# First version of a hand-synchronised kernel: bidirectional Mamba block, layer norms and a top-2 mixture of experts, software-pipelined over 8 batches

A Trainium2 kernel in raw Bass, reviewed for correctness before it was run.

## The reference

~~~python
import numpy as np
import jax
import jax.numpy as jnp
def _softmax(x, axis=-1):
    return jax.nn.softmax(x, axis=axis)
def _gelu(x):
    return jax.nn.gelu(x, approximate=True)
def _silu(x):
    return jax.nn.silu(x)
def _sigmoid(x):
    return jax.nn.sigmoid(x)
def _layernorm(x, axis=-1, eps=1e-05):
    m = jnp.mean(x, axis=axis, keepdims=True)
    v = jnp.var(x, axis=axis, keepdims=True)
    return (x - m) / jnp.sqrt(v + eps)
def _scatter_add(tgt, idx, src, axis=0):
    return tgt.at[idx].add(src)
def _segment_sum(src, seg, n):
    return jax.ops.segment_sum(src, seg, n)
kernel_name = 'mk_sandwich_d1_jaxref_r4_9d045a'
def setup_inputs(seed: int=0):
    np.random.seed(seed)
    _w = jnp.asarray
    def _L0_attn_setup():
        import jax, jax.numpy as jnp
        import numpy as np
        D_MODEL = 256
        ED = 512
        N = 16
        DT_RANK = 64
        K = 4
        B_SZ = 4
        L = 128
        def _causal_depthwise_conv(u, w, b):
            xc = jnp.transpose(u, (0, 2, 1))
            xc = jax.lax.conv_general_dilated(xc, w, window_strides=(1,), padding=[(K - 1, 0)], feature_group_count=ED, dimension_numbers=('NCH', 'OIH', 'NCH'))
            xc = xc + b[None, :, None]
            return jnp.transpose(xc, (0, 2, 1))
        def _ssm_branch(xz_half, z, conv_w, conv_b, Wx, Wdt, b_dt, A_log, Dp):
            x = jax.nn.silu(_causal_depthwise_conv(xz_half, conv_w, conv_b))
            dbc = x @ Wx.T
            delta = dbc[..., :DT_RANK]
            Bm = dbc[..., DT_RANK:DT_RANK + N]
            Cm = dbc[..., DT_RANK + N:]
            delta = jax.nn.softplus(delta @ Wdt.T + b_dt)
            A = -jnp.exp(A_log)
            dA = jnp.exp(delta[..., None] * A)
            bx = delta[..., None] * Bm[:, :, None, :] * x[..., None]
            dA_t = jnp.transpose(dA, (1, 0, 2, 3))
            bx_t = jnp.transpose(bx, (1, 0, 2, 3))
            c_t = jnp.transpose(Cm, (1, 0, 2))
            h0 = jnp.zeros((x.shape[0], ED, N), dtype=x.dtype)
            def step(h, inp):
                dAi, bxi, ci = inp
                h = dAi * h + bxi
                return (h, jnp.einsum('ben,bn->be', h, ci))
            _, ys = jax.lax.scan(step, h0, (dA_t, bx_t, c_t))
            y = jnp.transpose(ys, (1, 0, 2)) + Dp * x
            return y * jax.nn.silu(z)
        def _mamba_block(x, W_in, conv_w, conv_b, Wx, Wdt, b_dt, A_log, Dp, conv_w_b, conv_b_b, Wx_b, Wdt_b, b_dt_b, A_log_b, Dp_b, W_out):
            xz = x @ W_in.T
            xf, zf = (xz[..., :ED], xz[..., ED:])
            y = _ssm_branch(xf, zf, conv_w, conv_b, Wx, Wdt, b_dt, A_log, Dp)
            xz_r = xz[:, ::-1, :]
            xb, zb = (xz_r[..., :ED], xz_r[..., ED:])
            y_b = _ssm_branch(xb, zb, conv_w_b, conv_b_b, Wx_b, Wdt_b, b_dt_b, A_log_b, Dp_b)
            y = (y + y_b[:, ::-1, :]) * 0.5
            return y @ W_out.T
        key = jax.random.key(seed)
        ks = jax.random.split(key, 20)
        s = lambda k, shp, sc: jax.random.normal(k, shp, dtype=jnp.float32) * sc
        dt = jnp.exp(jax.random.uniform(ks[15], (ED,)) * (np.log(0.1) - np.log(0.001)) + np.log(0.001))
        dt = jnp.clip(dt, 0.0001, None)
        inv_dt = dt + jnp.log(-jnp.expm1(-dt))
        A_init = jnp.log(jnp.tile(jnp.arange(1, N + 1, dtype=jnp.float32), (ED, 1)))
        return {'x': s(ks[0], (B_SZ, L, D_MODEL), 1.0), 'W_in': s(ks[1], (2 * ED, D_MODEL), D_MODEL ** (-0.5)), 'conv_w': s(ks[2], (ED, 1, K), K ** (-0.5)), 'conv_b': s(ks[3], (ED,), 0.02), 'Wx': s(ks[4], (DT_RANK + 2 * N, ED), ED ** (-0.5)), 'Wdt': jax.random.uniform(ks[5], (ED, DT_RANK), minval=-DT_RANK ** (-0.5), maxval=DT_RANK ** (-0.5)), 'b_dt': inv_dt, 'A_log': A_init, 'Dp': jnp.ones((ED,), dtype=jnp.float32), 'conv_w_b': s(ks[6], (ED, 1, K), K ** (-0.5)), 'conv_b_b': s(ks[7], (ED,), 0.02), 'Wx_b': s(ks[8], (DT_RANK + 2 * N, ED), ED ** (-0.5)), 'Wdt_b': jax.random.uniform(ks[9], (ED, DT_RANK), minval=-DT_RANK ** (-0.5), maxval=DT_RANK ** (-0.5)), 'b_dt_b': inv_dt, 'A_log_b': A_init, 'Dp_b': jnp.ones((ED,), dtype=jnp.float32), 'W_out': s(ks[10], (D_MODEL, ED), ED ** (-0.5))}
    _L0_attn_in = _L0_attn_setup()
    def _L0_ffn_setup():
        import jax, jax.numpy as jnp
        import numpy as np
        D = 256
        H = 512
        E = 8
        TOP_K = 2
        N_SHARED = 1
        B, S = (2, 256)
        key = jax.random.key(seed)
        ks = jax.random.split(key, 12)
        sc = 0.02
        return {'hidden': jax.random.normal(ks[0], (B, S, D), jnp.float32), 'router_w': jax.random.normal(ks[1], (D, E), jnp.float32) * sc, 'router_b': jnp.zeros((E,), jnp.float32), 'sw1': jax.random.normal(ks[2], (D, H), jnp.float32) * sc, 'sb1': jnp.zeros((H,), jnp.float32), 'sw2': jax.random.normal(ks[3], (H, D), jnp.float32) * sc, 'sb2': jnp.zeros((D,), jnp.float32), 'rw1': jax.random.normal(ks[4], (E, D, H), jnp.float32) * sc, 'rb1': jnp.zeros((E, H), jnp.float32), 'rw2': jax.random.normal(ks[5], (E, H, D), jnp.float32) * sc, 'rb2': jnp.zeros((E, D), jnp.float32)}
    _L0_ffn_in = _L0_ffn_setup()
    _d = {'L0_attn_x': _L0_attn_in['x'], 'L0_attn_W_in': _L0_attn_in['W_in'], 'L0_attn_conv_w': _L0_attn_in['conv_w'], 'L0_attn_conv_b': _L0_attn_in['conv_b'], 'L0_attn_Wx': _L0_attn_in['Wx'], 'L0_attn_Wdt': _L0_attn_in['Wdt'], 'L0_attn_b_dt': _L0_attn_in['b_dt'], 'L0_attn_A_log': _L0_attn_in['A_log'], 'L0_attn_Dp': _L0_attn_in['Dp'], 'L0_attn_conv_w_b': _L0_attn_in['conv_w_b'], 'L0_attn_conv_b_b': _L0_attn_in['conv_b_b'], 'L0_attn_Wx_b': _L0_attn_in['Wx_b'], 'L0_attn_Wdt_b': _L0_attn_in['Wdt_b'], 'L0_attn_b_dt_b': _L0_attn_in['b_dt_b'], 'L0_attn_A_log_b': _L0_attn_in['A_log_b'], 'L0_attn_Dp_b': _L0_attn_in['Dp_b'], 'L0_attn_W_out': _L0_attn_in['W_out'], 'L0_ffn_router_w': _L0_ffn_in['router_w'], 'L0_ffn_router_b': _L0_ffn_in['router_b'], 'L0_ffn_sw1': _L0_ffn_in['sw1'], 'L0_ffn_sb1': _L0_ffn_in['sb1'], 'L0_ffn_sw2': _L0_ffn_in['sw2'], 'L0_ffn_sb2': _L0_ffn_in['sb2'], 'L0_ffn_rw1': _L0_ffn_in['rw1'], 'L0_ffn_rb1': _L0_ffn_in['rb1'], 'L0_ffn_rw2': _L0_ffn_in['rw2'], 'L0_ffn_rb2': _L0_ffn_in['rb2']}
    _x0 = _d['L0_attn_x']
    _d['L0_attn_x'] = jax.random.normal(jax.random.fold_in(jax.random.key(seed), 1), (8, 1024, 256), dtype=_x0.dtype)
    del _x0
    return _d
def reference(L0_attn_x, L0_attn_W_in, L0_attn_conv_w, L0_attn_conv_b, L0_attn_Wx, L0_attn_Wdt, L0_attn_b_dt, L0_attn_A_log, L0_attn_Dp, L0_attn_conv_w_b, L0_attn_conv_b_b, L0_attn_Wx_b, L0_attn_Wdt_b, L0_attn_b_dt_b, L0_attn_A_log_b, L0_attn_Dp_b, L0_attn_W_out, L0_ffn_router_w, L0_ffn_router_b, L0_ffn_sw1, L0_ffn_sb1, L0_ffn_sw2, L0_ffn_sb2, L0_ffn_rw1, L0_ffn_rb1, L0_ffn_rw2, L0_ffn_rb2):
    def _L0_attn_ref(x, W_in, conv_w, conv_b, Wx, Wdt, b_dt, A_log, Dp, conv_w_b, conv_b_b, Wx_b, Wdt_b, b_dt_b, A_log_b, Dp_b, W_out):
        import jax, jax.numpy as jnp
        import numpy as np
        D_MODEL = 256
        ED = 512
        N = 16
        DT_RANK = 64
        K = 4
        B_SZ = 4
        L = 128
        def _causal_depthwise_conv(u, w, b):
            xc = jnp.transpose(u, (0, 2, 1))
            xc = jax.lax.conv_general_dilated(xc, w, window_strides=(1,), padding=[(K - 1, 0)], feature_group_count=ED, dimension_numbers=('NCH', 'OIH', 'NCH'))
            xc = xc + b[None, :, None]
            return jnp.transpose(xc, (0, 2, 1))
        def _ssm_branch(xz_half, z, conv_w, conv_b, Wx, Wdt, b_dt, A_log, Dp):
            x = jax.nn.silu(_causal_depthwise_conv(xz_half, conv_w, conv_b))
            dbc = x @ Wx.T
            delta = dbc[..., :DT_RANK]
            Bm = dbc[..., DT_RANK:DT_RANK + N]
            Cm = dbc[..., DT_RANK + N:]
            delta = jax.nn.softplus(delta @ Wdt.T + b_dt)
            A = -jnp.exp(A_log)
            dA = jnp.exp(delta[..., None] * A)
            bx = delta[..., None] * Bm[:, :, None, :] * x[..., None]
            dA_t = jnp.transpose(dA, (1, 0, 2, 3))
            bx_t = jnp.transpose(bx, (1, 0, 2, 3))
            c_t = jnp.transpose(Cm, (1, 0, 2))
            h0 = jnp.zeros((x.shape[0], ED, N), dtype=x.dtype)
            def step(h, inp):
                dAi, bxi, ci = inp
                h = dAi * h + bxi
                return (h, jnp.einsum('ben,bn->be', h, ci))
            _, ys = jax.lax.scan(step, h0, (dA_t, bx_t, c_t))
            y = jnp.transpose(ys, (1, 0, 2)) + Dp * x
            return y * jax.nn.silu(z)
        def _mamba_block(x, W_in, conv_w, conv_b, Wx, Wdt, b_dt, A_log, Dp, conv_w_b, conv_b_b, Wx_b, Wdt_b, b_dt_b, A_log_b, Dp_b, W_out):
            xz = x @ W_in.T
            xf, zf = (xz[..., :ED], xz[..., ED:])
            y = _ssm_branch(xf, zf, conv_w, conv_b, Wx, Wdt, b_dt, A_log, Dp)
            xz_r = xz[:, ::-1, :]
            xb, zb = (xz_r[..., :ED], xz_r[..., ED:])
            y_b = _ssm_branch(xb, zb, conv_w_b, conv_b_b, Wx_b, Wdt_b, b_dt_b, A_log_b, Dp_b)
            y = (y + y_b[:, ::-1, :]) * 0.5
            return y @ W_out.T
        return _mamba_block(x, W_in, conv_w, conv_b, Wx, Wdt, b_dt, A_log, Dp, conv_w_b, conv_b_b, Wx_b, Wdt_b, b_dt_b, A_log_b, Dp_b, W_out)
    def _L0_ffn_ref(hidden, router_w, router_b, sw1, sb1, sw2, sb2, rw1, rb1, rw2, rb2):
        import jax, jax.numpy as jnp
        import numpy as np
        D = 256
        H = 512
        E = 8
        TOP_K = 2
        N_SHARED = 1
        B, S = (2, 256)
        b, s, d = hidden.shape
        T = b * s
        flat = hidden.reshape(T, d)
        router_logits = flat @ router_w + router_b
        router_probs = jax.nn.softmax(router_logits, axis=-1)
        topk_probs, topk_idx = jax.lax.top_k(router_probs, TOP_K)
        weights = jnp.zeros_like(router_probs).at[jnp.arange(T)[:, None], topk_idx].add(topk_probs)
        sh = jax.nn.gelu(flat @ sw1 + sb1, approximate=False)
        shared_out = (sh @ sw2 + sb2) / N_SHARED
        h1 = jax.nn.gelu(jnp.einsum('td,edh->teh', flat, rw1) + rb1[None], approximate=False)
        expert_out = jnp.einsum('teh,ehd->ted', h1, rw2) + rb2[None]
        mixed = jnp.einsum('ted,te->td', expert_out, weights)
        return (shared_out + mixed).reshape(b, s, d)
    x = L0_attn_x
    x = x + _layernorm(_L0_attn_ref(_layernorm(x, axis=-1), L0_attn_W_in, L0_attn_conv_w, L0_attn_conv_b, L0_attn_Wx, L0_attn_Wdt, L0_attn_b_dt, L0_attn_A_log, L0_attn_Dp, L0_attn_conv_w_b, L0_attn_conv_b_b, L0_attn_Wx_b, L0_attn_Wdt_b, L0_attn_b_dt_b, L0_attn_A_log_b, L0_attn_Dp_b, L0_attn_W_out), axis=-1)
    x = x + _layernorm(_L0_ffn_ref(_layernorm(x, axis=-1), L0_ffn_router_w, L0_ffn_router_b, L0_ffn_sw1, L0_ffn_sb1, L0_ffn_sw2, L0_ffn_sb2, L0_ffn_rw1, L0_ffn_rb1, L0_ffn_rw2, L0_ffn_rb2), axis=-1)
    return x
_drawn_inputs = setup_inputs
def setup_inputs(seed=0):
    import zlib
    import numpy as np
    out = dict(_drawn_inputs(seed))
    spreads = {'L0_attn_Dp': (1.0, 0.2),
     'L0_attn_Dp_b': (1.0, 0.2),
     'L0_ffn_router_b': (0.0, 0.1),
     'L0_ffn_sb1': (0.0, 0.1),
     'L0_ffn_sb2': (0.0, 0.1),
     'L0_ffn_rb1': (0.0, 0.296),
     'L0_ffn_rb2': (0.0, 0.1)}
    factors = {'L0_attn_conv_b': 4.337,
     'L0_attn_Wdt': 3.019,
     'L0_attn_conv_b_b': 3.928,
     'L0_attn_Wdt_b': 3.069}
    for name, (base, spread) in spreads.items():
        noise = np.random.default_rng([zlib.crc32(name.encode()), seed]).standard_normal(out[name].shape)
        drawn = base * np.exp(spread * noise) if base else spread * noise
        out[name] = jnp.asarray(drawn.astype(out[name].dtype))
    for name, factor in factors.items():
        out[name] = (out[name] * factor).astype(out[name].dtype)
    return out
~~~

## The kernel

A first version; none has passed the check yet.

The kernel computes the whole layer in one program. It runs 16 scan windows (8 batches, two directions), each of 64 state-by-channel units, with ACT producing the decays in PSUM, Pool the drives, DVE the scans and C-weighted sums, and PE the transposes. Projections, convolution, gating, routing and experts are generators whose steps are woven between scan units. `Mark` and `Lane` record each producer's semaphore count and emit only the waits an engine has not yet made.

~~~python
from contextlib import ExitStack
import concourse.bass as bass
from concourse import mybir
F32 = mybir.dt.float32
ALU = mybir.AluOpType
ACT = mybir.ActivationFunctionType
AX_X = mybir.AxisListType.X
P = 128
BANK = 512
TAPS = 4
EPS = 1e-5
TOP_K = 2
CHAN_CONV_W, CHAN_CONV_B, CHAN_B_DT, CHAN_D, CHAN_A = 0, 4, 5, 6, 7
class Mark:
    def __init__(self, nc, ctx, name, step=1):
        self.sem = ctx.enter_context(nc.semaphore(name))
        self.step = step
        self.count = 0
    def on(self, instruction):
        self.count += self.step
        instruction.then_inc(self.sem, self.step)
        return (self, self.count)
class Lane:
    def __init__(self, engine):
        self.e = engine
        self.seen = {}
    def need(self, *marks):
        for m in marks:
            if m is None:
                continue
            mark, count = m
            if self.seen.get(mark, 0) < count:
                self.e.wait_ge(mark.sem, count)
                self.seen[mark] = count
def mamba_moe(nc, x, w_in_t, chan, wx_t, wdt_t, w_out_t, router_w, router_b, w1, b1_t, w2, b2, out):
    NB, L, D = x.shape
    ED = w_out_t.shape[0]
    DTR = wdt_t.shape[1]
    NP = wx_t.shape[2]
    N = (NP - DTR) // 2
    NX = w1.shape[0]
    E = router_w.shape[1]
    H = w1.shape[2]
    NCH = chan.shape[1] // 2
    DC, EC, HC, TB, NH = D // P, ED // P, H // P, L // P, L // BANK
    QB = BANK // P
    assert ED == BANK and H == BANK and L % BANK == 0 and D % P == 0
    PAD = TAPS
    XZW = L + 2 * PAD
    UNITS = N * EC
    NW = 2 * NB
    LOOKAHEAD = 2
    JIT_LEAD = 3
    ctx = ExitStack()
    with ctx:
        def sb(name, shape):
            return ctx.enter_context(nc.sbuf_tensor(name, shape, F32))
        def mark(name, step=1):
            return Mark(nc, ctx, name, step)
        w_in_sb = sb("w_in_sb", [P, DC, 2 * ED])
        wx_sb = sb("wx_sb", [P, 2, EC, NP])
        wdt_sb = sb("wdt_sb", [DTR, 2, ED])
        w_out_sb = sb("w_out_sb", [P, EC, D])
        chan_sb = sb("chan_sb", [P, EC, 2 * NCH])
        neg_a = sb("neg_a", [P, EC, 2, N])
        diag_d = sb("diag_d", [P, 2, EC, P])
        ident = sb("ident", [P, P])
        router_sb = sb("router_sb", [P, DC, E])
        router_b_sb = sb("router_b_sb", [P, E])
        b1_sb = sb("b1_sb", [P, HC, NX])
        b2_sb = sb("b2_sb", [NX, D])
        rank = sb("rank", [P, TB, E])
        minus_half = sb("minus_half", [P, TB])
        expert_w = sb("expert_w", [P, 3, DC * H])
        xu = sb("xu", [P, 2, EC, L])
        delta = sb("delta", [P, EC, L])
        sp_tmp = sb("sp_tmp", [P, L])
        h = sb("h", [P, 2, EC, L])
        b_row = sb("b_row", [P, 2, L])
        drive = sb("drive", [P, 2, L])
        y = sb("y", [P, TB, ED])
        xn_t = sb("xn_t", [P, DC, L])
        dbc = sb("dbc", [NP, L])
        c_col = sb("c_col", [P, 2, TB, N])
        xn2_t = sb("xn2_t", [P, DC, L])
        acc = sb("acc", [P, TB, D])
        work = sb("work", [P, QB * ED + 7 * ED])
        stats = sb("stats", [P, TB, 6])
        mv = sb("mv", [P, TB, 2])
        rstd = sb("rstd", [P, TB])
        logits = sb("logits", [P, TB, E])
        sel1 = sb("sel1", [P, TB, E])
        sel2 = sb("sel2", [P, TB, E])
        cand = sb("cand", [P, TB, E])
        peak = sb("peak", [P, TB])
        mix = sb("mix", [P, TB, NX])
        tokens = work[:, 0:TB * D].rearrange("p (b d) -> p b d", b=TB)
        xz_pad = work[:, TB * D:TB * D + 2 * XZW].rearrange("p (s t) -> p s t", s=2)
        dx_stage = work[:, TB * D + 2 * XZW:TB * D + 2 * XZW + 2 * ED].rearrange("p (s e) -> p s e", s=2)
        z_quad = work[:, 0:QB * ED].rearrange("p (b e) -> p b e", b=QB)
        g_tile = work[:, QB * ED:QB * ED + 6 * ED].rearrange("p (s k e) -> p s k e", s=2, k=3)
        yg_t = work[:, QB * ED + 6 * ED:QB * ED + 7 * ED].rearrange("p (c t) -> p c t", c=EC)
        h1 = work[:, 0:2 * HC * BANK].rearrange("p (g m t) -> p g m t", g=2, m=HC)
        mix_t = work[0:NX, 2 * HC * BANK:2 * HC * BANK + L]
        decay = [ctx.enter_context(nc.psum_tensor(f"decay{i}", [P, L], F32)) for i in range(2)]
        h_t = [ctx.enter_context(nc.psum_tensor(f"h_t{i}", [P, ED], F32)) for i in range(2)]
        side = [ctx.enter_context(nc.psum_tensor(f"side{i}", [P, BANK], F32)) for i in range(2)]
        b_dram = nc.dram_tensor("b_dram", [2, N, L], F32, kind="Internal").ap()
        xn_dram = nc.dram_tensor("xn_dram", [2, P, DC * L], F32, kind="Internal").ap()
        dx_dram = nc.dram_tensor("dx_dram", [2, 2, L, ED], F32, kind="Internal").ap()
        y_dram = nc.dram_tensor("y_dram", [L, ED], F32, kind="Internal").ap()
        x1_dram = nc.dram_tensor("x1_dram", [P, TB * D], F32, kind="Internal").ap()
        pe, dve, act, pool, sp = (Lane(e) for e in (nc.tensor, nc.vector, nc.scalar, nc.gpsimd, nc.sync))
        m_const = mark("m_const", 16)
        m_ident = mark("m_ident")
        m_neg_a = mark("m_neg_a")
        m_setup = mark("m_setup")
        m_setup_pool = mark("m_setup_pool")
        m_decay = mark("m_decay")
        m_drive = mark("m_drive")
        m_scan = mark("m_scan")
        m_turn = mark("m_turn")
        m_y = mark("m_y")
        m_dt_mm = mark("m_dt_mm")
        m_dt_act = mark("m_dt_act")
        m_delta = mark("m_delta")
        m_u = mark("m_u")
        m_brow = [mark(f"m_brow{i}", 16) for i in range(2)]
        m_bdram = mark("m_bdram", 16)
        m_ydump = [mark(f"m_ydump{i}", 16) for i in range(TB)]
        m_side_mm = mark("m_side_mm")
        m_side_act = mark("m_side_act")
        m_side_dve = mark("m_side_dve")
        m_side_pool = mark("m_side_pool")
        m_tok = mark("m_tok", 16)
        m_xnst = mark("m_xnst", 16)
        m_xnld = mark("m_xnld", 16)
        m_dxst = [mark(f"m_dxst{i}", 16) for i in range(2)]
        m_gld = [[mark(f"m_gld{i}{k}", 16) for k in range(3)] for i in range(2)]
        m_x1st = mark("m_x1st", 16)
        m_x1ld = mark("m_x1ld", 16)
        m_ew = [mark(f"m_ew{i}", 16) for i in range(3)]
        m_out = mark("m_out", 16)
        loads = [
            (w_in_sb[:, :, :], w_in_t.rearrange("(c p) e -> p c e", p=P)),
            (chan_sb[:, :, :], chan.rearrange("(c p) k -> p c k", p=P)),
            (wx_sb[:, 0, :, :], wx_t[0].rearrange("(c p) k -> p c k", p=P)),
            (wx_sb[:, 1, :, :], wx_t[1].rearrange("(c p) k -> p c k", p=P)),
            (wdt_sb[:, 0, :], wdt_t[0]),
            (wdt_sb[:, 1, :], wdt_t[1]),
            (w_out_sb[:, :, :], w_out_t.rearrange("(c p) d -> p c d", p=P)),
            (router_sb[:, :, :], router_w.rearrange("(c p) e -> p c e", p=P)),
            (router_b_sb[:, :], router_b.rearrange("(a e) -> a e", a=1).to_broadcast([P, E])),
            (b1_sb[:, :, :], b1_t.rearrange("(m p) x -> p m x", p=P)),
            (b2_sb[:, :], b2),
        ]
        for dst, src in loads:
            consts = m_const.on(sp.e.dma_start(dst, src))
        pool.need(m_ident.on(pool.e.memset(ident[:, :], 0.0)))
        ident_ready = m_ident.on(pool.e.affine_select(
            out=ident[:, :], in_=ident[:, :], compare_op=ALU.not_equal, fill=1.0, base=0,
            pattern=[[-1, P]], channel_multiplier=1))
        half_ready = m_setup_pool.on(pool.e.memset(minus_half[:, :], -0.5))
        for e in range(E):
            rank_ready = m_setup_pool.on(pool.e.memset(rank[:, :, e:e + 1], float(E - e)))
        ones_ready = m_setup_pool.on(pool.e.memset(mix[:, :, E:NX], 1.0))
        dve.need(consts, ident_ready)
        for d in range(2):
            for c in range(EC):
                k = d * NCH + CHAN_D
                diag_ready = m_setup.on(dve.e.tensor_scalar(
                    diag_d[:, d, c, :], ident[:, :], chan_sb[:, c, k:k + 1], None, ALU.mult))
        act.e.preload_act_table_set("natural_log_exp_and_others")
        act.need(consts)
        for d in range(2):
            k = d * NCH + CHAN_A
            ea = m_neg_a.on(act.e.activation(neg_a[:, :, d, :], chan_sb[:, :, k:k + N], ACT.Exp))
        act.need(ea)
        neg_a_ready = m_neg_a.on(act.e.mul(neg_a[:, :, :, :], neg_a[:, :, :, :], -1.0))
        def chan_col(d, c, k):
            return chan_sb[:, c, d * NCH + k:d * NCH + k + 1]
        bank_free = [None, None]
        bank_held = [False, False]
        bank_next = [0]
        def take_bank():
            i = bank_next[0] % 2
            if bank_held[i]:
                i = 1 - i
            assert not bank_held[i]
            bank_next[0] = i + 1
            bank_held[i] = True
            pe.need(bank_free[i])
            return i
        def give_bank(i, token):
            bank_free[i] = token
            bank_held[i] = False
        def products(dst, pairs, m):
            for i, (lhs, rhs) in enumerate(pairs):
                last = pe.e.matmul(dst, lhs, rhs, start=(i == 0), stop=(i == len(pairs) - 1))
            return m.on(last)
        def turns(items, m):
            for dst, src in items:
                k = src.shape[0]
                last = pe.e.transpose(dst, src, ident[0:k, 0:k])
            return m.on(last)
        decay_done, drive_done, scan_done = {}, {}, {}
        turn_done, y_done = {}, {}
        delta_ready, u_ready, x_ready, x_read = {}, {}, {}, {}
        dbc_ready, dbc_read, c_ready, b_stored, b_row_ready = {}, {}, {}, {}, {}
        y_dumped, y_loaded = {}, {}
        xn_ready, xn_stored, xn_loaded = {}, {}, {}
        dx_stored, dx_loaded = {}, {}
        xn_t_read = [None]
        work_read = []
        acc_read = [None]
        xn2_read = [None]
        x1_loaded = [None]
        x1_stored = [None]
        mix_read = [None]
        def hand_over(*marks):
            work_read[:] = [m for m in marks if m is not None]
        def start_window_chunk(w, c):
            b, d = divmod(w, 2)
            prev_last = (w * UNITS) - EC + c
            for s in range(NH):
                i = take_bank()
                pe.need(dbc_ready[w])
                mm = products(side[i][:, :], [(wdt_sb[:, d, c * P:(c + 1) * P],
                                               dbc[0:DTR, s * BANK:(s + 1) * BANK])], m_dt_mm)
                act.need(mm, decay_done.get(prev_last))
                pre = m_dt_act.on(act.e.activation(delta[:, c, s * BANK:(s + 1) * BANK], side[i][:, :],
                                                   ACT.Identity, bias=chan_col(d, c, CHAN_B_DT)))
                give_bank(i, pre)
            dbc_read[w] = mm
            act.need(pre, delta_ready.get("tmp"))
            tmp = m_dt_act.on(act.e.activation(sp_tmp[:, :], delta[:, c, :], ACT.Abs))
            act.need(tmp)
            tmp = m_dt_act.on(act.e.activation(sp_tmp[:, :], sp_tmp[:, :], ACT.Exp, scale=-1.0))
            act.need(tmp)
            tmp = m_dt_act.on(act.e.activation(sp_tmp[:, :], sp_tmp[:, :], ACT.Ln, bias=1.0))
            dve.need(tmp)
            delta_ready[w, c] = delta_ready["tmp"] = m_delta.on(dve.e.scalar_tensor_tensor(
                out=delta[:, c, :], in0=delta[:, c, :], scalar=0.0, in1=sp_tmp[:, :],
                op0=ALU.max, op1=ALU.add))
            pool.need(delta_ready[w, c], x_ready[w], x_read[w])
            u_ready[w, c] = m_u.on(pool.e.tensor_tensor(xu[:, d, c, :], xu[:, d, c, :], delta[:, c, :], ALU.mult))
        def load_b_row(gn):
            w, n = divmod(gn, N)
            sp.need(b_stored[w], drive_done.get((gn - 2) * EC + EC - 1))
            b_row_ready[gn] = m_brow[gn % 2].on(sp.e.dma_start(
                b_row[:, gn % 2, :], b_dram[w % 2, n:n + 1, :].to_broadcast([P, L])))
        def feed_unit(k):
            gn, c = divmod(k, EC)
            w, n = divmod(gn, N)
            d = w % 2
            act.need(neg_a_ready, delta_ready[w, c], scan_done.get(k - 2))
            decay_done[k] = m_decay.on(act.e.activation(decay[k % 2][:, :], delta[:, c, :], ACT.Exp,
                                                        scale=neg_a[:, c, d, n:n + 1]))
            pool.need(u_ready[w, c], b_row_ready[gn], scan_done.get(k - 2))
            drive_done[k] = m_drive.on(pool.e.tensor_tensor(drive[:, k % 2, :], xu[:, d, c, :],
                                                            b_row[:, gn % 2, :], ALU.mult))
        def scan_unit(k):
            gn, c = divmod(k, EC)
            d = (gn // N) % 2
            dve.need(decay_done[k], drive_done[k], turn_done.get((gn - 2) * TB + TB - 1))
            o, a, v = h[:, gn % 2, c, :], decay[k % 2][:, :], drive[:, k % 2, :]
            if d:
                o, a, v = h[:, gn % 2, c, ::-1], decay[k % 2][:, ::-1], drive[:, k % 2, ::-1]
            scan_done[k] = m_scan.on(dve.e.tensor_tensor_scan(o, a, v, 0.0, ALU.mult, ALU.add))
        def turn_tile(i):
            gn, tb = divmod(i, TB)
            pe.need(ident_ready, scan_done[gn * EC + EC - 1], y_done.get(i - 2))
            turn_done[i] = turns([(h_t[i % 2][:, c * P:(c + 1) * P],
                                   h[:, gn % 2, c, tb * P:(tb + 1) * P]) for c in range(EC)], m_turn)
        def sum_tile(i):
            gn, tb = divmod(i, TB)
            w, n = divmod(gn, N)
            b, d = divmod(w, 2)
            c_n = c_col[:, w % 2, tb, n:n + 1]
            if d == 0 and n == 0:
                dve.need(turn_done[i], c_ready[w], y_dumped.get((b - 1, tb)))
                y_done[i] = m_y.on(dve.e.tensor_scalar(y[:, tb, :], h_t[i % 2][:, :], c_n, None, ALU.mult))
            else:
                dve.need(turn_done[i], c_ready[w], y_done[i - TB])
                y_done[i] = m_y.on(dve.e.scalar_tensor_tensor(
                    out=y[:, tb, :], in0=h_t[i % 2][:, :], scalar=c_n, in1=y[:, tb, :],
                    op0=ALU.mult, op1=ALU.add))
            if d == 1 and n == N - 1:
                sp.need(y_done[i], y_loaded.get((b - 1, tb)))
                y_dumped[b, tb] = m_ydump[tb].on(sp.e.dma_start(y_dram[tb * P:(tb + 1) * P, :], y[:, tb, :]))
        def norm_tokens(src, dst, token):
            dve.need(token, norm_free[0])
            for tb in range(TB):
                st = m_side_dve.on(dve.e.bn_stats(stats[:, tb, :], src[:, tb, :]))
            yield 0.0
            dve.need(st)
            for tb in range(TB):
                st = m_side_dve.on(dve.e.bn_aggr(mv[:, tb, :], stats[:, tb, :]))
            dve.need(st)
            st = m_side_dve.on(dve.e.tensor_scalar(rstd[:, :], mv[:, :, 1], EPS, None, ALU.add))
            pool.need(st, half_ready)
            r = m_side_pool.on(pool.e.tensor_tensor(rstd[:, :], rstd[:, :], minus_half[:, :], ALU.pow))
            yield 0.0
            yield 0.0
            dve.need(r)
            for tb in range(TB):
                st = m_side_dve.on(dve.e.tensor_scalar(dst[:, tb, :], src[:, tb, :], mv[:, tb, 0:1],
                                                       rstd[:, tb:tb + 1], ALU.subtract, ALU.mult))
                if tb == TB // 2:
                    yield 0.0
            norm_free[0] = st
            normed[0] = st
        norm_free, normed = [None], [None]
        def turn_tokens(src, dst, token, dst_free):
            pe.need(token, ident_ready)
            for c in range(DC):
                for s in range(NH):
                    i = take_bank()
                    t = turns([(side[i][:, q * P:(q + 1) * P], src[:, s * QB + q, c * P:(c + 1) * P])
                               for q in range(QB)], m_side_mm)
                    yield 0.5
                    act.need(t, dst_free)
                    e = m_side_act.on(act.e.copy(dst[:, c, s * BANK:(s + 1) * BANK], side[i][:, :]))
                    give_bank(i, e)
            turned[0] = (t, e)
        turned = [None]
        def prepare(w):
            b, d = divmod(w, 2)
            busy = tuple(work_read)
            if d == 0:
                sp.need(*busy)
                t = m_tok.on(sp.e.dma_start(tokens[:, :, :], x[b].rearrange("(b p) d -> p b d", p=P)))
                yield 0.0
                yield from norm_tokens(tokens, tokens, t)
                yield from turn_tokens(tokens, xn_t, normed[0], xn_t_read[0])
                tokens_turned, xn_ready[b] = turned[0]
                sp.need(xn_ready[b], xn_loaded.get(b - 2))
                xn_stored[b] = m_xnst.on(sp.e.dma_start(xn_dram[b % 2], xn_t[:, :, :].rearrange("p c t -> p (c t)")))
            pool.need(*busy)
            pool.e.memset(xz_pad[:, :, 0:PAD], 0.0)
            pads = m_side_pool.on(pool.e.memset(xz_pad[:, :, PAD + L:XZW], 0.0))
            xz_read = [None, None]
            buffer_free = drive_done.get((w - 1) * UNITS - 1)
            pe.need(consts)
            for c in range(EC):
                zb = xz_pad[:, c % 2, :]
                for s in range(NH):
                    i = take_bank()
                    pe.need(xn_ready[b])
                    mm = products(side[i][:, :], [(w_in_sb[:, k, c * P:(c + 1) * P],
                                                   xn_t[:, k, s * BANK:(s + 1) * BANK]) for k in range(DC)], m_side_mm)
                    yield 1.8
                    act.need(mm, xz_read[c % 2], *busy)
                    xz = m_side_act.on(act.e.copy(zb[:, PAD + s * BANK:PAD + (s + 1) * BANK], side[i][:, :]))
                    give_bank(i, xz)
                dve.need(xz, pads, buffer_free)
                starts = [PAD + (TAPS - 1 - k) * (1 if d else -1) for k in range(TAPS)]
                v = m_side_dve.on(dve.e.tensor_scalar(
                    xu[:, d, c, :], zb[:, starts[0]:starts[0] + L], chan_col(d, c, CHAN_CONV_W),
                    chan_col(d, c, CHAN_CONV_B), ALU.mult, ALU.add))
                for k in range(1, TAPS):
                    yield 0.0
                    dve.need(v)
                    v = m_side_dve.on(dve.e.scalar_tensor_tensor(
                        out=xu[:, d, c, :], in0=zb[:, starts[k]:starts[k] + L],
                        scalar=chan_col(d, c, CHAN_CONV_W + k), in1=xu[:, d, c, :], op0=ALU.mult, op1=ALU.add))
                xz_read[c % 2] = v
            if d == 1:
                xn_t_read[0] = mm
            yield 0.0
            act.need(v)
            x_ready[w] = m_side_act.on(act.e.activation(xu[:, d, :, :], xu[:, d, :, :], ACT.Silu))
            act.e.preload_act_table_set("natural_log_exp_and_others")
            yield 0.0
            for s in range(NH):
                i = take_bank()
                pe.need(x_ready[w])
                mm = products(side[i][0:NP, :], [(wx_sb[:, d, c, :], xu[:, d, c, s * BANK:(s + 1) * BANK])
                                                 for c in range(EC)], m_side_mm)
                yield 3.6
                act.need(mm, dbc_read.get(w - 1), b_stored.get(w - 1), c_ready.get(w - 1))
                dbc_ready[w] = m_side_act.on(act.e.copy(dbc[:, s * BANK:(s + 1) * BANK], side[i][0:NP, :]))
                give_bank(i, dbc_ready[w])
            sp.need(dbc_ready[w], b_row_ready.get((w - 1) * N - 1), b_row_ready.get((w - 1) * N - 2))
            b_stored[w] = m_bdram.on(sp.e.dma_start(b_dram[w % 2], dbc[DTR:DTR + N, :]))
            for s in range(NH):
                i = take_bank()
                pe.need(dbc_ready[w], ident_ready)
                t = turns([(side[i][:, q * NP:(q + 1) * NP], dbc[:, (s * QB + q) * P:(s * QB + q + 1) * P])
                           for q in range(QB)], m_side_mm)
                yield 0.5
                act.need(t, y_done.get((w - 1) * N * TB - 1))
                c_ready[w] = m_side_act.on(act.e.copy(
                    c_col[:, w % 2, s * QB:(s + 1) * QB, :],
                    side[i][:, 0:QB * NP].rearrange("p (q k) -> p q k", q=QB)[:, :, DTR + N:NP]))
                give_bank(i, c_ready[w])
            for tb in range(TB):
                i = take_bank()
                pe.need(diag_ready)
                for c in range(EC):
                    mm = pe.e.matmul(side[i][:, c * P:(c + 1) * P], xu[:, d, c, tb * P:(tb + 1) * P],
                                     diag_d[:, d, c, :], start=True, stop=True)
                mm = m_side_mm.on(mm)
                yield 1.0
                act.need(mm, dx_stored.get("stage", {}).get(tb % 2), *busy)
                e = m_side_act.on(act.e.copy(dx_stage[:, tb % 2, :], side[i][:, :]))
                give_bank(i, e)
                sp.need(e, dx_loaded.get((b - 2, d, tb)))
                dx_stored[w, tb] = m_dxst[tb % 2].on(sp.e.dma_start(
                    dx_dram[b % 2, d, tb * P:(tb + 1) * P, :], dx_stage[:, tb % 2, :]))
                dx_stored.setdefault("stage", {})[tb % 2] = dx_stored[w, tb]
            x_read[w] = mm
            hand_over(v, e, dx_stored[w, TB - 1], dx_stored[w, TB - 2], *([tokens_turned] if d == 0 else []))
        def gate(b):
            busy = tuple(work_read)
            sp.need(xn_t_read[0], xn_stored[b])
            xn_loaded[b] = m_xnld.on(sp.e.dma_start(xn_t[:, :, :].rearrange("p c t -> p (c t)"), xn_dram[b % 2]))
            tile_read = [None, None]
            yg_read = None
            z_read = None
            def load_tiles(tb):
                rows = slice(tb * P, (tb + 1) * P)
                sources = [(y_dram[rows, :], y_dumped[b, tb]),
                           (dx_dram[b % 2, 0, rows, :], dx_stored[2 * b, tb]),
                           (dx_dram[b % 2, 1, rows, :], dx_stored[2 * b + 1, tb])]
                for k, (src, stored) in enumerate(sources):
                    sp.need(stored, tile_read[tb % 2], *busy)
                    got[tb, k] = m_gld[tb % 2][k].on(sp.e.dma_start(g_tile[:, tb % 2, k, :], src))
                y_loaded[b, tb] = got[tb, 0]
                dx_loaded[b, 0, tb] = got[tb, 1]
                dx_loaded[b, 1, tb] = got[tb, 2]
            got = {}
            load_tiles(0)
            yield 0.0
            for quad in range(TB // QB):
                for q in range(QB):
                    tb = quad * QB + q
                    i = take_bank()
                    pe.need(xn_loaded[b])
                    mm = products(side[i][:, :], [(xn_t[:, k, tb * P:(tb + 1) * P], w_in_sb[:, k, ED:2 * ED])
                                                  for k in range(DC)], m_side_mm)
                    yield 1.8
                    act.need(mm, z_read, *busy)
                    z = m_side_act.on(act.e.copy(z_quad[:, q, :], side[i][:, :]))
                    give_bank(i, z)
                act.need(z)
                z = m_side_act.on(act.e.activation(z_quad[:, :, :], z_quad[:, :, :], ACT.Silu))
                act.e.preload_act_table_set("natural_log_exp_and_others")
                for q in range(QB):
                    tb = quad * QB + q
                    if tb + 1 < TB:
                        load_tiles(tb + 1)
                    t = g_tile[:, tb % 2, :, :]
                    pool.need(got[tb, 0], got[tb, 1])
                    v = m_side_pool.on(pool.e.tensor_tensor(t[:, 0, :], t[:, 0, :], t[:, 1, :], ALU.add))
                    pool.need(got[tb, 2], v)
                    v = m_side_pool.on(pool.e.tensor_tensor(t[:, 0, :], t[:, 0, :], t[:, 2, :], ALU.add))
                    pool.need(z, v)
                    z_read = m_side_pool.on(pool.e.tensor_tensor(t[:, 0, :], t[:, 0, :], z_quad[:, q, :], ALU.mult))
                    yield 0.0
                    yield 0.0
                    i = take_bank()
                    pe.need(z_read)
                    tile_read[tb % 2] = turns([(side[i][:, c * P:(c + 1) * P], t[:, 0, c * P:(c + 1) * P])
                                               for c in range(EC)], m_side_mm)
                    yield 0.5
                    act.need(tile_read[tb % 2], yg_read)
                    e = m_side_act.on(act.e.copy(yg_t[:, :, :].rearrange("p c t -> p (c t)"), side[i][:, :]))
                    give_bank(i, e)
                    yield 0.0
                    i = take_bank()
                    pe.need(e)
                    yg_read = products(side[i][:, 0:D], [(yg_t[:, c, :], w_out_sb[:, c, :]) for c in range(EC)], m_side_mm)
                    yield 1.8
                    act.need(yg_read, acc_read[0])
                    o = m_side_act.on(act.e.mul(acc[:, tb, :], side[i][:, 0:D], 0.5))
                    give_bank(i, o)
            xn_t_read[0] = mm
            sp.need(z_read)
            t = m_tok.on(sp.e.dma_start(tokens[:, :, :], x[b].rearrange("(b p) d -> p b d", p=P)))
            yield from norm_tokens(acc, acc, o)
            dve.need(normed[0], t)
            r = m_side_dve.on(dve.e.tensor_tensor(acc[:, :, :], acc[:, :, :], tokens[:, :, :], ALU.add))
            sp.need(r, x1_loaded[0])
            x1_stored[0] = m_x1st.on(sp.e.dma_start(x1_dram, acc[:, :, :].rearrange("p b d -> p (b d)")))
            yield 0.0
            yield from norm_tokens(acc, tokens, r)
            yield from turn_tokens(tokens, xn2_t, normed[0], xn2_read[0])
            tokens_turned, xn2_ready[0] = turned[0]
            hand_over(tokens_turned)
        xn2_ready = [None]
        def route(b):
            busy = tuple(work_read)
            i = take_bank()
            pe.need(xn2_ready[0])
            for tb in range(TB):
                lg = products(side[i][:, tb * E:(tb + 1) * E],
                              [(xn2_t[:, k, tb * P:(tb + 1) * P], router_sb[:, k, :]) for k in range(DC)], m_side_mm)
            yield 1.5
            dve.need(lg)
            v = m_side_dve.on(dve.e.tensor_tensor(
                logits[:, :, :], side[i][:, 0:TB * E].rearrange("p (b e) -> p b e", b=TB),
                router_b_sb[:, :].rearrange("p (a e) -> p a e", a=1).to_broadcast([P, TB, E]), ALU.add))
            give_bank(i, v)
            def step(instruction):
                v = m_side_dve.on(instruction)
                dve.need(v)
                return v
            def wide():
                return peak[:, :].rearrange("p (b a) -> p b a", a=1).to_broadcast([P, TB, E])
            dve.need(v)
            step(dve.e.tensor_reduce(peak[:, :], logits[:, :, :], AX_X, ALU.max))
            v = step(dve.e.tensor_tensor(logits[:, :, :], logits[:, :, :], wide(), ALU.subtract))
            act.need(v)
            v = m_side_act.on(act.e.activation(logits[:, :, :], logits[:, :, :], ACT.Exp))
            yield 0.0
            yield 0.0
            dve.need(v)
            step(dve.e.tensor_reduce(peak[:, :], logits[:, :, :], AX_X, ALU.add))
            step(dve.e.reciprocal(peak[:, :], peak[:, :]))
            step(dve.e.tensor_tensor(logits[:, :, :], logits[:, :, :], wide(), ALU.mult))
            dve.need(rank_ready, ones_ready, mix_read[0])
            def first_of_largest(p, sel):
                step(dve.e.tensor_reduce(peak[:, :], p, AX_X, ALU.max))
                step(dve.e.tensor_tensor(cand[:, :, :], p, wide(), ALU.is_equal))
                step(dve.e.tensor_tensor(cand[:, :, :], cand[:, :, :], rank[:, :, :], ALU.mult))
                step(dve.e.tensor_reduce(peak[:, :], cand[:, :, :], AX_X, ALU.max))
                step(dve.e.tensor_tensor(sel, cand[:, :, :], wide(), ALU.is_equal))
            first_of_largest(logits[:, :, :], sel1[:, :, :])
            yield 0.0
            step(dve.e.scalar_tensor_tensor(out=mix[:, :, 0:E], in0=sel1[:, :, :], scalar=-2.0,
                                            in1=logits[:, :, :], op0=ALU.mult, op1=ALU.add))
            first_of_largest(mix[:, :, 0:E], sel2[:, :, :])
            step(dve.e.tensor_tensor(sel1[:, :, :], sel1[:, :, :], sel2[:, :, :], ALU.add))
            mixed = step(dve.e.tensor_tensor(mix[:, :, 0:E], logits[:, :, :], sel1[:, :, :], ALU.mult))
            yield 0.0
            for s in range(NH):
                i = take_bank()
                pe.need(mixed)
                t = turns([(side[i][0:NX, q * P:(q + 1) * P], mix[:, s * QB + q, :]) for q in range(QB)], m_side_mm)
                yield 0.5
                act.need(t, *busy)
                mt = m_side_act.on(act.e.copy(mix_t[:, s * BANK:(s + 1) * BANK], side[i][0:NX, :]))
                give_bank(i, mt)
            for tb in range(TB):
                i = take_bank()
                pe.need(mt, x1_stored[0])
                mm = products(side[i][:, 0:D], [(mix_t[:, tb * P:(tb + 1) * P], b2_sb[:, :])], m_side_mm)
                yield 0.6
                act.need(mm, x1_stored[0])
                acc_done[tb] = m_side_act.on(act.e.copy(acc[:, tb, :], side[i][:, 0:D]))
                give_bank(i, acc_done[tb])
            hand_over(*busy, mm)
        acc_done = {}
        expert_loaded, expert_read = {}, {}
        def load_expert(s):
            if s >= 2 * NX * NB or s in expert_loaded:
                return
            xp, k = divmod(s % (2 * NX), 2)
            src = w1[xp].rearrange("(c p) n -> p c n", p=P) if k == 0 else w2[xp].rearrange("(c p) n -> p c n", p=P)
            sp.need(expert_read.get(s - 3))
            expert_loaded[s] = m_ew[s % 3].on(sp.e.dma_start(
                expert_w[:, s % 3, :].rearrange("p (c n) -> p c n", n=src.shape[2]), src))
        h1_read = [None, None]
        def experts(b, first, last):
            busy = tuple(work_read)
            for xp in range(first, last):
                s = 2 * (b * NX + xp)
                load_expert(s)
                load_expert(s + 1)
                wi = expert_w[:, s % 3, :].rearrange("p (c n) -> p c n", n=H)
                wo = expert_w[:, (s + 1) % 3, :].rearrange("p (c n) -> p c n", n=D)
                hid = [None, None]
                for g in range(NH):
                    for m in range(HC):
                        i = take_bank()
                        pe.need(expert_loaded[s])
                        mm = products(side[i][:, :], [(wi[:, k, m * P:(m + 1) * P],
                                                       xn2_t[:, k, g * BANK:(g + 1) * BANK]) for k in range(DC)], m_side_mm)
                        yield 1.8
                        act.need(mm, h1_read[g], *busy)
                        e = m_side_act.on(act.e.activation(h1[:, g, m, :], side[i][:, :], ACT.Identity,
                                                           bias=b1_sb[:, m, xp:xp + 1]))
                        give_bank(i, e)
                    act.need(e)
                    hid[g] = m_side_act.on(act.e.activation(h1[:, g, :, :], h1[:, g, :, :], ACT.Gelu))
                    act.e.preload_act_table_set("natural_log_exp_and_others")
                expert_read[s] = mm
                load_expert(s + 2)
                for g in range(NH):
                    for q in range(QB):
                        tb = g * QB + q
                        i = take_bank()
                        pe.need(hid[g], expert_loaded[s + 1])
                        mm = products(side[i][:, 0:D], [(h1[:, g, m, q * P:(q + 1) * P], wo[:, m, :])
                                                        for m in range(HC)], m_side_mm)
                        yield 1.8
                        dve.need(mm, acc_done[tb])
                        acc_done[tb] = m_side_dve.on(dve.e.scalar_tensor_tensor(
                            out=acc[:, tb, :], in0=side[i][:, 0:D], scalar=mix[:, tb, xp:xp + 1],
                            in1=acc[:, tb, :], op0=ALU.mult, op1=ALU.add))
                        give_bank(i, acc_done[tb])
                    h1_read[g] = mm
                expert_read[s + 1] = mm
            hand_over(*busy, mm)
            if last == NX:
                xn2_read[0] = mm
                mix_read[0] = acc_done[TB - 1]
        def finish(b):
            busy = tuple(work_read)
            sp.need(x1_stored[0], *busy)
            x1_loaded[0] = m_x1ld.on(sp.e.dma_start(tokens[:, :, :].rearrange("p b d -> p (b d)"), x1_dram))
            yield from norm_tokens(acc, acc, acc_done[TB - 1])
            dve.need(normed[0], x1_loaded[0])
            r = m_side_dve.on(dve.e.tensor_tensor(acc[:, :, :], acc[:, :, :], tokens[:, :, :], ALU.add))
            sp.need(r)
            acc_read[0] = m_out.on(sp.e.dma_start(out[b].rearrange("(b p) d -> p b d", p=P), acc[:, :, :]))
            hand_over(r)
        SPLIT = 4
        def side_work(w):
            b, d = divmod(w, 2)
            if d == 0:
                yield from prepare(w + 1)
                if b > 0:
                    yield from gate(b - 1)
                    yield from route(b - 1)
                    yield from experts(b - 1, 0, SPLIT)
            else:
                if b + 1 < NB:
                    yield from prepare(w + 1)
                if b > 0:
                    yield from experts(b - 1, SPLIT, NX)
                    yield from finish(b - 1)
        def side_cost(w):
            b, d = divmod(w, 2)
            cost = (14.4 + 7.2 + 1 + 8) * (d == 0 or b + 1 < NB)
            if b > 0:
                cost += 14.4 + TB * 2.3 + 8 + SPLIT * 28.8 if d == 0 else (NX - SPLIT) * 28.8
            return max(cost, 150.0)
        for _ in prepare(0):
            pass
        NU = NW * UNITS
        def feed(k):
            if k + JIT_LEAD < NU and (k + JIT_LEAD) % UNITS < EC:
                kj = k + JIT_LEAD
                start_window_chunk(kj // UNITS, kj % UNITS)
            if k % EC == 0 and k + EC < NU:
                load_b_row(k // EC + 1)
            if k < NU:
                feed_unit(k)
        for c in range(JIT_LEAD):
            start_window_chunk(0, c)
        load_b_row(0)
        for k in range(LOOKAHEAD):
            feed(k)
        tile = 0
        for k in range(NU + EC):
            w = k // UNITS
            if k % UNITS == 0 and w < NW:
                work_now = side_work(w)
                rate = side_cost(w) / (2 * (UNITS - EC))
                done = spent = 0.0
            if k < NU:
                feed(k + LOOKAHEAD)
                scan_unit(k)
            for half in range(2):
                if k >= EC:
                    i = 2 * (k - EC) + half
                    if i == 0:
                        turn_tile(0)
                    nxt = i + 1
                    if nxt < (k // EC) * TB if k < NU else nxt < NU * TB // EC:
                        turn_tile(nxt)
                    sum_tile(i)
                    if nxt >= (k // EC) * TB and k < NU and nxt < NU * TB // EC:
                        late_turn = nxt
                        pending_turn = True
                    else:
                        pending_turn = False
                else:
                    pending_turn = False
                if w < NW:
                    done += rate
                    while spent < done or (k % UNITS >= UNITS - EC and half == 1):
                        step = next(work_now, None)
                        if step is None:
                            break
                        spent += step + 0.15
                if pending_turn and (k + 1) % EC == 0:
                    turn_tile(late_turn)
            if w < NW and k % UNITS == UNITS - 1:
                for _ in work_now:
                    pass
        for task in (gate(NB - 1), route(NB - 1), experts(NB - 1, 0, NX), finish(NB - 1)):
            for _ in task:
                pass
        sp.need((m_out, m_out.count), (m_bdram, m_bdram.count), (m_xnst, m_xnst.count), (m_x1st, m_x1st.count),
                *[(m, m.count) for m in m_dxst + m_ydump])
def kernel(**inputs):
    import numpy as np
    import concourse.bacc as bacc
    from concourse.bass_utils import run_bass_kernel_spmd as run
    a = {k: np.asarray(v) for k, v in inputs.items()}
    def chan(s):
        cols = [a["L0_attn_conv_w" + s][:, 0, :], a["L0_attn_conv_b" + s][:, None], a["L0_attn_b_dt" + s][:, None],
                a["L0_attn_Dp" + s][:, None], a["L0_attn_A_log" + s]]
        return np.concatenate(cols, axis=1)
    arrays = {
        "x": a["L0_attn_x"],
        "w_in_t": a["L0_attn_W_in"].T,
        "chan": np.concatenate([chan(""), chan("_b")], axis=1),
        "wx_t": np.stack([a["L0_attn_Wx"].T, a["L0_attn_Wx_b"].T]),
        "wdt_t": np.stack([a["L0_attn_Wdt"].T, a["L0_attn_Wdt_b"].T]),
        "w_out_t": a["L0_attn_W_out"].T,
        "router_w": a["L0_ffn_router_w"],
        "router_b": a["L0_ffn_router_b"],
        "w1": np.concatenate([a["L0_ffn_rw1"], a["L0_ffn_sw1"][None]]),
        "b1_t": np.concatenate([a["L0_ffn_rb1"], a["L0_ffn_sb1"][None]]).T,
        "w2": np.concatenate([a["L0_ffn_rw2"], a["L0_ffn_sw2"][None]]),
        "b2": np.concatenate([a["L0_ffn_rb2"], a["L0_ffn_sb2"][None]]),
    }
    arrays = {f"in_{k}": np.ascontiguousarray(v) for k, v in arrays.items()}
    nc = bacc.Bacc("TRN2", target_bir_lowering=False, num_devices=1)
    args = [nc.dram_tensor(k, v.shape, mybir.dt.from_np(v.dtype), kind="ExternalInput").ap() for k, v in arrays.items()]
    out = nc.dram_tensor("out", a["L0_attn_x"].shape, F32, kind="ExternalOutput").ap()
    mamba_moe(nc, *args, out)
    r = run(nc, [arrays], core_ids=[0])
    return r.results[0]["out"]
~~~

## The check

The check is the build for the chip, then a run in the instruction-level simulator with its race detector on. The run must end, and the outputs must be finite and agree with the reference within bounds. The ways it can end:

A. it passes
B. a data race: two accesses to the same memory (SBUF, PSUM or DRAM) that nothing orders, a PSUM bank conflict among them
C. a semaphore race: a wait that different increments can meet, or an increment or clear that is not ordered with a wait and can change what the wait sees
D. deadlock or hang: instructions wait on each other for ever, whether the build finds the cycle, the simulator stops, or the run times out
E. NaN or inf turns up in an output or on the way
F. wrong values: finite, but they differ from the reference by more than the check allows
G. a read of memory that was never written or still holds another tile's data, or an access out of bounds
H. the build refuses the kernel: no space, an operand or instruction that the hardware rules do not allow, or a check of the builder such as low-precision accumulation
I. the chip stops the program with an error

## The review, before the run

**Space and build.** The SBUF tensors sum to 52,948 floats, or 211,792 bytes per partition. About 208 KiB (212,992 bytes) is usable, so they fit with roughly 1.2 KB spare. PSUM takes 4 banks for `decay`, 2 for `h_t` and 2 for `side`, exactly 8. About 46 semaphores are used. No Pool instruction touches PSUM, and every DVE instruction has at most one PSUM input. The remaining build doubts are the Pool `ALU.pow` and the negative-step scan operands.

**Deadlock.** Each wait names an instruction already emitted, so no cycle can form. The same rule has a cost: a token not yet emitted comes back from `.get()` as None, and `Lane.need` skips it silently. Every `.get` therefore has to be checked against emission order.

**`decay` and `drive`, two slots each (least trusted).** ACT writes `decay[k % 2]`, Pool writes `drive[:, k % 2, :]`, and DVE reads both in `scan_unit(k)`. The only release is `scan_done.get(k - 2)` in `feed_unit`.

- The prologue feeds units 0 and 1.
- The main loop then runs `feed(k + LOOKAHEAD)` before `scan_unit(k)`, with `LOOKAHEAD = 2`.
- At k=0, `feed_unit(2)` asks for `scan_done.get(0)`, but `scan_unit(0)` is emitted on the next line. The result is None and no wait is emitted.
- The same holds at every k: `feed_unit(k+2)` looks up `scan_done[k]` one line too early.

Other orderings do not help at unit 2. ACT waits only for `neg_a_ready` and `delta_ready[0, 2]`, and that DVE instruction precedes scan 0. Pool waits for `u_ready` and `b_row_ready`, which come from multiplies and DMAs, never from scans. So ACT may rewrite `decay[0]` with unit 2 while scan 0 reads it or before it starts, and Pool may do the same to `drive[:, 0, :]`.

This is an unordered write against a read in SBUF and in PSUM. In PSUM, ACT and DVE meet in the same bank and quadrants; the page "PSUM — Partial Sum Buffer" of the Trainium skill says that pairing raises a collision error and is not arbitrated. Values would be wrong too, but the race comes first.

**`xn_t` and `m_xnst`.** `prepare(0)` stores `xn_t` to `xn_dram`. `prepare(2)` overwrites `xn_t` after `dst_free`, which is only `xn_t_read[0]`, a matmul. `xn_stored[0]` is first awaited later, in `gate(0)`. That is a second unordered pair, DMA read against ACT write. Store 1 is also issued on `m_xnst` before anything waits for store 0, so `gate(0)`'s wait for 16 could be met partly by store 1. Later waits on other SP DMAs do not close this; "DMA: Bandwidth & Descriptors" in the Trainium skill says DMAs on one queue are not ordered by completion.

**Checked and found safe.**
- `b_row`: `load_b_row` looks up `drive_done[k-1]`, already emitted by `feed(k-1)`.
- `h_t`: `turn_tile(i+1)` needs `y_done[i-1]`, emitted in the previous half step.
- `h`: the last turn of state gn-2 is emitted at k=4gn-1, before scan 4gn.
- `side` banks: at most one is held across a yield, and the reader's token is awaited by `pe.need(bank_free[i])`.
- `xu`: `buffer_free` is the last drive of window w-2, already emitted.
- `delta`: `decay_done[prev_last]` is unit k-1, emitted.
- `work` overlays: `busy` and `hand_over` carry the last readers. `yg_t` shares 16 floats with `dx_stage`, covered by ACT's wait on `busy`.
- `y_dram`, `dx_dram`, `x1_dram`: stores and reloads are awaited both ways.
- PSUM accumulation: each group in a shared bank finishes before the next starts.
- Numerics: softplus as max(x,0)+ln(1+exp(-|x|)), top-2 by rank and layer norm match the reference.
- No unwritten memory is read.

Chances: A 1%, B 88%, C 3%, D 1%, E 0.5%, F 2%, G 0.5%, H 3.5%, I 0.5%.

Forecast: B

## The result

The version failed with a data race.

~~~text
RaceCondition: Single-core race (core 0)
WRITE(decay0) without proper synchronization with prior op WRITE(decay0) which is Activation instruction #49, but this WRITE is only synchronized with Activation instructions through #47.
Prior Instruction I-425 : ACT Activation wait:S[m_neg_a]>=3 out=[dt.float32@decay0_set:[[1024, 128], [1, 1024]]] in=[dt.float32@delta_set:[[4096, 128], [1, 1024]], 0, dt.float32@neg_a_set:[[128, 128], [1, 1]], 0] func=ActivationFunctionType.Exp  update:S[m_decay]++1
Current Instruction I-432 : ACT Activation out=[dt.float32@decay0_set:[[1024, 128], [1, 1024]]] in=[dt.float32@delta_set+2048:[[4096, 128], [1, 1024]], 0, dt.float32@neg_a_set+64:[[128, 128], [1, 1]], 0] func=ActivationFunctionType.Exp  update:S[m_decay]++1
~~~

## The repair

A later version passed the same check. Against the failing version:

~~~diff
--- before.py
+++ after.py
@@ -661,8 +661,8 @@
                 rate = side_cost(w) / (2 * (UNITS - EC))
                 done = spent = 0.0
             if k < NU:
+                scan_unit(k)
                 feed(k + LOOKAHEAD)
-                scan_unit(k)
             for half in range(2):
                 if k >= EC:
                     i = 2 * (k - EC) + half
~~~

## Why

`decay` has two PSUM buffers, and `feed_unit(k)` writes `decay[k % 2]`. Its only release of the buffer is `scan_done.get(k - 2)`, in the line `act.need(neg_a_ready, delta_ready[w, c], scan_done.get(k - 2))`. The Pool write of `drive[:, k % 2, :]` uses the same lookup.

The main loop emitted `feed(k + LOOKAHEAD)` before `scan_unit(k)`, with `LOOKAHEAD = 2`. So `feed_unit(k + 2)` looked up `scan_done[k]`, an entry that `scan_unit(k)` creates one line later. `.get` returned None and `Lane.need` skipped it. This happened at every k, so no feed ever waited for a scan through this token.

The message fits the first case. Its two instructions can be identified by their operands:

- I-425 reads `delta_set` and `neg_a_set` at offset 0, which is unit 0.
- I-432 reads `delta_set+2048`, which is c = 2 with 1024 elements per chunk. It also reads `neg_a_set+64`, which is c = 2 with 32 elements per chunk. That is unit 2, written to the same `decay0`.

The ACT numbers agree as well.

| ACT work before unit 0 | Instructions |
|---|---|
| `neg_a` setup | 3 |
| `prepare(0)`: 4 `xn_t` copies, 8 `xz` copies, 1 Silu, 2 `dbc`, 2 `c_col`, 8 `dx_stage` | 25 |
| four window chunks of 5 | 20 |
| Total | 48 |

Unit 0 is therefore #49. #48 is the `Ln` of chunk 3, which waits for the `Exp` before it, #47. That is the "through #47" of the message.

Unit 2 carries no wait because ACT had already met its other two requirements:

- I-425 shows the wait `m_neg_a>=3`.
- `delta_ready[0, 2]` is count 3 of `m_delta`. Chunk 3, emitted inside `feed(0)`, had already waited for it through `delta_ready.get("tmp")`.

So nothing told ACT that unit 0 had completed. The detector reported the two writes on the same engine. The more serious missing edge is the one between scan 0's read of `decay0` and the write by unit 2; the same missing token leaves both open.

The repair moves `scan_unit(k)` above `feed(k + LOOKAHEAD)`. Now `scan_done[k]` exists when unit k + 2 is fed, and ACT and Pool wait for `m_scan` to reach k + 1. Scan k itself waits for `decay_done[k]` and `drive_done[k]`. One wait therefore orders the older write, then the scan's reads, then the new write, for both `decay` and `drive`. This is a real ordering and does not merely quiet the check.

The move adds no cycle. Of the feeds, scan k needs only unit k, fed two trips earlier, or in the prologue for k = 0 and 1; the turn it looks up, from state 2 on, was emitted in an earlier trip. The other lookups inside `feed` name no scan and refer to instructions already emitted. For example, `prev_last` for the chunk started by `feed(k + 2)` is unit k + 1. The diff contains no other change.

The evidence does not settle whether scan 0 had begun reading when the detector stopped. It also shows no separate report for `drive`; that part follows from the code alone.

## On a chip

Yes, harm is likely: in the failing order ACT can overwrite `decay0` while scan 0 reads it or before it starts, which gives wrong scan results, and Pool can do the same to `drive`. By "PSUM — Partial Sum Buffer" of the Trainium skill, an ACT write and a DVE read that overlap in one bank and quadrant also raise a collision error. This rests on the code and that page; no chip run is shown, and whether the pair of ACT writes named in the message would do harm by itself is not shown.

## The review in hindsight

The forecast and the cause were right. The deciding step was to set emission order against the lookup: "`feed_unit(2)` asks for `scan_done.get(0)`, but `scan_unit(0)` is emitted on the next line", followed by the check that no other wait covers unit 2. The review expected the ACT write against the scan's read; the tool reported the two ACT writes, from the same missing token. ACT's other two requirements for unit 2 had in fact been met earlier, so I-432 carried no wait at all.

One claim was wrong: the "second unordered pair" on `xn_t` and the shared `m_xnst`. The repaired version leaves both alone and passes. The failing step was "Later waits on other SP DMAs do not close this".

`prepare(2)` begins with `sp.need(*busy)`, which includes the last `dx_stored` tokens of `prepare(1)`. The token load, the norm, the transposes and the ACT copy into `xn_t` all follow from it. Those stores were issued after the `xn_t` store, and both have a dimension of 128 outermost on each side, so each uses 16 engines.

The page that sentence leaned on also says that an engine's semaphore increment lands only after every earlier write from that engine. The full count therefore covers the `xn_t` store. The review took the general rule without working out this case. How the detector itself orders these DMAs is not shown.

## What to carry to other kernels

Where waits come from a table filled as instructions are emitted, and a missing entry is skipped silently, list for each lookup the line that stores the entry and check that it runs first. With S buffers and a lookahead of S, the consumer of unit k must be emitted before the producer of unit k + S. An assertion that the entry exists once k is at least S would expose the mistake at build time (not run). Before calling a DMA unordered, look for a DMA issued later on the same queue and on all the same engines whose full count is awaited; when writing a kernel, wait for the first DMA's own semaphore instead.
